# A change to a kernel

A Trainium2 kernel in raw Bass. Each change is traced through the code before it is run; then its result is given, and at the end why.

## The inputs

From the reference program:

~~~python
kernel_name = 'mk_macaron_d1_jaxref_r8_dd4d49'
~~~

The reference program's inputs, by name, type and shape:

~~~text
L0_attn_X: float32 [16, 256, 128]
L0_attn_Wq: float32 [2048, 128]
L0_attn_Wk: float32 [2048, 128]
L0_attn_Wv: float32 [2048, 128]
L0_attn_Wo: float32 [128, 2048]
L0_attn_lambda_q1: float32 [8, 128]
L0_attn_lambda_k1: float32 [8, 128]
L0_attn_lambda_q2: float32 [8, 128]
L0_attn_lambda_k2: float32 [8, 128]
L0_attn_rms_scale: float32 [256]
L0_ffn_gamma: float32 [128]
L0_ffn_wq: float32 [1024, 128]
L0_ffn_keys: float32 [8, 32, 2, 64]
L0_ffn_table_down: float32 [8192, 128]
L0_ffn_table_up: float32 [8192, 128]
~~~

## The kernel

This version passes the check below. Parts that the changes do not touch are left out, as marked.

~~~python
import math
from contextlib import ExitStack
import concourse.bass as bass
from concourse import mybir
F32 = mybir.dt.float32
BF16 = mybir.dt.bfloat16
ALU = mybir.AluOpType
ACT = mybir.ActivationFunctionType
AX = mybir.AxisListType
P = 128
HEADS = 8
DIM_HEAD = 128
KEYS = 32
EXPERTS = KEYS * KEYS
TOPK = 16
EPS = 1e-5
NORM_FLOOR = 1e-12
LAMBDA_INIT = 0.8 - 0.6 * math.exp(-0.3 * 1)
LOWEST = -3.0e38
BLOCKS = [(0, 1, 16), (1, 1, 8), (2, 2, 5), (4, 4, 3), (8, 8, 1)]
# ... lines 21 to 27 stand in the diff
    def __add__(self, k):
        return Count(self.j, self.a, self.b + k)
    def __sub__(self, k):
        return self + (-k)
    def __mul__(self, k):
        return Count(self.j, self.a * k, self.b * k)
    def odd(self):
        assert self.a % 2 == 0
        return self.b % 2
    def value(self):
        if isinstance(self.j, int):
            return self.a * self.j + self.b
        return self.j * self.a + self.b if self.a else self.b
def reach(engine, sem, count):
    v = count.value() if isinstance(count, Count) else count
    if not isinstance(v, int) or v > 0:
        engine.wait_ge(sem, v)
def build(nc, x, wq16, keysT, gamma, wq_a, wk_a, wv_a, wvT, woT, rms, lam_q, lam_k, downT, up,
# ... lines 46 to 51 left out
    with ctx:
        def sb(name, shape, dt=F32):
            return ctx.enter_context(nc.sbuf_tensor(name, shape, dt))
        def ps(name, shape):
            return ctx.enter_context(nc.psum_tensor(name, shape, F32))
        def sem(name):
            return ctx.enter_context(nc.semaphore(name))
# ... lines 59 to 63 left out
        down = sb("down", [P, EXPERTS])
        up_sb = sb("up_sb", [P, EXPERTS // P, P])
        select_f = sb("select_f", [P, EXPERTS])
        select_sb = sb("select_sb", [P, EXPERTS], BF16)
        ident_sb = sb("ident_sb", [P, P])
        ident_b = sb("ident_b", [P, P], BF16)
        ones = sb("ones", [P, P])
        wqa_sb = sb("wqa_sb", [P, 2 * HEADS, P])
        wka_sb = sb("wka_sb", [P, 2 * HEADS, P])
        wva_sb = sb("wva_sb", [P, 2 * HEADS, P])
        woT_sb = sb("woT_sb", [P, 2 * HEADS, P])
        rms_sb = sb("rms_sb", [P, 2])
        m_sb = sb("m_sb", [P, 2 * HEADS, P])
        wn_sb = sb("wn_sb", [P, HEADS, 3 * P])
        lamq_sb = sb("lamq_sb", [P, 2 * HEADS])
        lamk_sb = sb("lamk_sb", [P, 2 * HEADS])
        lam_prod = sb("lam_prod", [P, 2 * HEADS])
        lam_exp = sb("lam_exp", [P, 2, HEADS])
        neg_lam = sb("neg_lam", [P, HEADS])
        z = sb("z", [P, P])
        zT = sb("zT", [P, 2, P])
        sim = sb("sim", [P, 2, 2 * HEADS, KEYS])
        high_mid = sb("high_mid", [P, HEADS, 2, 2 * KEYS], BF16)
        rest_mid = sb("rest_mid", [P, HEADS, 2 * KEYS])
        low = sb("low", [P, HEADS, 2 * KEYS], BF16)
        high_midT = sb("high_midT", [P, 2, HEADS, P], BF16)
        lowT = sb("lowT", [P, 2, HEADS // 2, P], BF16)
        stats = sb("stats", [P, 6])
        meanvar = sb("meanvar", [P, 2])
        scale = sb("scale", [P, 3])
# ... lines 94 to 106 left out
        bias = sb("bias", [P, 2, HEADS])
        e_buf = sb("e_buf", [P, 2, EXPERTS])
        w_buf = sb("w_buf", [P, 2, EXPERTS])
        p_acc = sb("p_acc", [P, 2, EXPERTS])
        act_h = sb("act_h", [P, 2, EXPERTS])
        g_buf = sb("g_buf", [P, EXPERTS])
        gT = sb("gT", [P, EXPERTS])
# ... lines 114 to 117 left out
        r_sb = sb("r_sb", [P, 2, P])
        xl = sb("xl", [P, 2, P])
        xlT = sb("xlT", [P, 2 * P])
        t_sb = sb("t_sb", [P, 4 * P])
        row_max = sb("row_max", [P, 4])
# ... lines 123 to 129 stand in the diff
        yT = sb("yT", [P, 2 * P])
        squares = sb("squares", [P, 2, 2 * P])
        sq_sum = sb("sq_sum", [P, 2])
        inv_a = sb("inv_a", [P, 2])
        inv_b = sb("inv_b", [P, 2])
        mean_sq = sb("mean_sq", [P, 2])
# ... lines 136 to 145 stand in the diff
        consts_in = sem("consts_in")
        att_w_in = sem("att_w_in")
        lam_in = sem("lam_in")
        ones_set = sem("ones_set")
        consts_b = sem("consts_b")
# ... lines 151 to 153 left out
        lam_mm = sem("lam_mm")
# ... lines 155 to 163 left out
        z_ready = sem("z_ready")
        zT_mm = sem("zT_mm")
        zT_ready = sem("zT_ready")
        sim_mm = sem("sim_mm")
        sim_ready = sem("sim_ready")
# ... lines 169 to 176 stand in the diff
        z_ln_ready = sem("z_ln_ready")
        bias_ready = sem("bias_ready")
        h_mm = sem("h_mm")
        gelu_done = sem("gelu_done")
        scores_ready = sem("scores_ready")
# ... lines 182 to 185 left out
        gT_mm = sem("gT_mm")
        gT_ready = sem("gT_ready")
        out_mm = sem("out_mm")
        x_updated = sem("x_updated")
# ... lines 190 to 193 left out
        xlT_ready = sem("xlT_ready")
        t_mm = sem("t_mm")
        t_ready = sem("t_ready")
        att_scores = sem("att_scores")
        neg_max_ready = sem("neg_max_ready")
        att_exp = sem("att_exp")
        a_ready = sem("a_ready")
        aT_mm = sem("aT_mm")
        aT_ready = sem("aT_ready")
# ... lines 203 to 208 stand in the diff
        att_added = sem("att_added")
        vector_step = sem("vector_step")
        stored = sem("stored")
        block = ctx.enter_context(nc.Block())
        def tile_of(n):
# ... lines 214 to 223 left out
        def steps_of(j):
            if isinstance(j, int):
                if j <= 0:
                    return [(k, Count(0, 0, 2 * (j + 1) + k)) for k in range(2)]
                if j >= BATCHES - 1:
                    return [(k, Count(0, 0, LAST - 3 + 2 * (j - BATCHES + 1) + k)) for k in range(2)]
            return [(k, Count(j, 4, k)) for k in range(STEPS)]
        RUNS = [(0, 1), (2, 3), (4, LAST - 4), (LAST - 3, LAST - 2), (LAST - 1, LAST)]
        def in_run(n, d):
            if not isinstance(n.j, int):
                return True
            first, last = next(run for run in RUNS if run[0] <= n.value() <= run[1])
            return first <= n.value() + d <= last
        def attention_stages(j, units):
            if isinstance(j, int) and not 0 <= j < BATCHES:
                return [[] for _ in range(units)]
            todo = [[] for _ in range(32)]
# ... lines 241 to 247 stand in the diff
            if units == 32:
                return todo
            return [todo[2 * u] + todo[2 * u + 1] for u in range(units)]
        def all_rounds(engine, one_round):
            for j in range(-1, LOOP[0]):
# ... lines 253 to 258 left out
        def _(sp):
# ... lines 260 to 262 left out
            sp.dma_start(ident_sb[:, :], ident).then_inc(consts_in, 16)
            sp.dma_start(x_all[:, 0:4, :], x[:, 0:4, :]).then_inc(x_in, 16)
            sp.dma_start(select_f[:, :], select).then_inc(consts_in, 16)
            sp.dma_start(down[:, :], downT).then_inc(tables_in, 16)
            sp.dma_start(up_sb[:, :, :], up).then_inc(tables_in, 16)
# ... lines 268 to 271 left out
            sp.dma_start(wva_sb[:, :, :], wv_a).then_inc(att_w_in, 16)
            sp.dma_start(woT_sb[:, :, :], woT).then_inc(att_w_in, 16)
            sp.dma_start(rms_sb[:, :], rms).then_inc(att_w_in, 16)
            sp.dma_start(wn_sb[:, :, 0:2 * P], wvT).then_inc(att_w_in, 16)
            sp.dma_start(x_all[:, 4:TILES, :], x[:, 4:TILES, :]).then_inc(x_in, 16)
            with sp.Fori(0, BATCHES - 2) as b:
                sp.wait_ge(x_updated, b * 4 + 8)
                sp.dma_start(out[:, bass.ds(b * 2, 2), :], x_all[:, bass.ds(b * 2, 2), :]).then_inc(stored, 16)
            for b in range(BATCHES - 2, BATCHES):
                sp.wait_ge(x_updated, LAST + 1 - 2 * (BATCHES - 1 - b))
                sp.dma_start(out[:, 2 * b:2 * b + 2, :], x_all[:, 2 * b:2 * b + 2, :]).then_inc(stored, 16)
            sp.wait_ge(stored, 16 * BATCHES)
# ... lines 284 to 293 stand in the diff
                    half = slice(q * 512, (q + 1) * 512)
                    mm(s_ps[:, h % 2, half], high_midT[:, n.odd(), h, :], select_sb[:, half],
                       start=True, stop=False)
                for q in range(2):
                    half = slice(q * 512, (q + 1) * 512)
                    last = mm(s_ps[:, h % 2, half], lowT[r:r + 64, n.odd(), h // 2, :],
                              select_sb[r:r + 64, half], start=False, stop=True)
# ... lines 301 to 382 stand in the diff
                last = mm(misc[:, g * KEYS:(g + 1) * KEYS], wq16_sb[:, p * HEADS + h, :], keys_sb[:, g, :],
                          start=True, stop=True)
# ... lines 385 to 391 stand in the diff
                          start=True, stop=True)
# ... lines 393 to 401 stand in the diff
            pe.wait_ge(consts_b, 2)
            pe.wait_ge(tables_in, 32)
            pe.wait_ge(w_sim_ready, 2)
            pe.wait_ge(lam_exped, 1)
            pe.wait_ge(m_ready, 1)
            def begin(n):
# ... lines 408 to 415 stand in the diff
                stages = attention_stages(j, UNITS * len(steps))
                if isinstance(j, int) and j == 0:
                    pe.wait_ge(n_ready, 1)
# ... lines 419 to 444 stand in the diff
        def _(act):
            go = nc.scalar.activation
            def head_exp(n, h):
                g = n * UNITS + h
                if h == 0:
                    reach(act, bias_ready, n + 1)
                reach(act, scores_ready, g + 1)
                go(e_buf[:, h % 2, :], s_ps[:, h % 2, :], ACT.Exp,
                   bias=bias[:, n.odd(), h:h + 1]).then_inc(exp_done, 1)
            def copy_zT(m):
                reach(act, zT_mm, m + 1)
                go(zT[:, m.odd(), :], misc[:, 0:P], ACT.Copy).then_inc(zT_ready, 1)
            def copy_sim(m):
                reach(act, sim_mm, m + 1)
# ... lines 459 to 473 stand in the diff
            def best_ln(m):
                reach(act, z_sum_ready, m + 1)
                go(z_ln[:, :], z_sum[:, :], ACT.Ln).then_inc(z_ln_ready, 1)
            def attention(stage, j, h):
# ... lines 478 to 527 stand in the diff
            def one_round(j):
                steps = steps_of(j)
                stages = attention_stages(j, UNITS * len(steps))
                for k, n in steps:
                    if not in_run(n, -1):
                        begin(n)
                    for u in range(UNITS):
                        if u == 6 and in_run(n, 1):
                            best_exp(n + 1)
                        if u == 7 and in_run(n, 1):
                            best_ln(n + 1)
                        if u < UNITS - 1:
# ... lines 540 to 549 stand in the diff
                            copy_gT(n - 1)
                        if u == 4 and in_run(n, 2):
                            copy_zT(n + 2)
# ... lines 553 to 561 stand in the diff
        @block.gpsimd
        def _(pool):
            pool.memset(ones[:, :], 1.0).then_inc(ones_set, 1)
            pool.memset(minus_half[:, :], -0.5).then_inc(half_set, 1)
# ... lines 566 to 568 left out
            def z_scale(m):
                reach(pool, var_ready, m + 1)
                inverse_root(scale[:, 2:3], scale[:, 1:2]).then_inc(scale_ready, 1)
            def parts(m):
                reach(pool, high_ready, m + 1)
                scores = sim[:, m.odd(), :, :].rearrange("p (h a) k -> p h (a k)", a=2)
                nc.gpsimd.tensor_tensor(rest_mid[:, :, :], scores, high_mid[:, :, 0, :],
                                        ALU.subtract).then_inc(parts_step, 1)
                nc.gpsimd.tensor_tensor(high_mid[:, :, 1, :], scores, high_mid[:, :, 0, :],
                                        ALU.subtract).then_inc(parts_step, 1)
                reach(pool, parts_step, m * 2 + 2)
                nc.gpsimd.tensor_tensor(low[:, :, :], rest_mid[:, :, :], high_mid[:, :, 1, :],
                                        ALU.subtract).then_inc(parts_ready, 1)
            def attention(stage, j, h):
                a = Count(j, HEADS, h or 0)
# ... lines 584 to 590 stand in the diff
                steps = steps_of(j)
                stages = attention_stages(j, UNITS * len(steps))
                for k, n in steps:
                    if not in_run(n, -1):
                        z_scale(n)
                        z_scale(n + 1)
                        parts(n)
                    for h in range(UNITS):
                        added = n * (UNITS - 1) + (h - 1)
                        if h:
                            reach(pool, mask_done, n * UNITS + h + 1)
                            reach(pool, head_added, added)
                            nc.gpsimd.tensor_tensor(p_acc[:, n.odd(), :], p_acc[:, n.odd(), :],
                                                    w_buf[:, added.odd(), :],
                                                    ALU.add).then_inc(head_added, 1)
                        if h == 2 and in_run(n, 2):
                            z_scale(n + 2)
                        if h == 2 and in_run(n, 1):
                            parts(n + 1)
# ... lines 610 to 617 stand in the diff
        @block.vector
        def _(dve):
            v = nc.vector
            made = [0]
            def step(ins):
                ins.then_inc(vector_step, 1)
                made[0] += 1
                return made[0]
            def use(number):
                dve.wait_ge(vector_step, number)
# ... lines 628 to 635 left out
            def variance(m):
                use(step(v.bn_stats(out=stats[:, :], in_=x_rows(tile_of(m)))))
                use(step(v.bn_aggr(out=meanvar[:, :], in_=stats[:, :])))
                use(step(v.tensor_scalar(scale[:, 0:1], meanvar[:, 1:2], EPS, NORM_FLOOR ** 2 / P,
                                         ALU.add, ALU.mult)))
                v.tensor_tensor(scale[:, 1:2], meanvar[:, 1:2], scale[:, 0:1], ALU.max).then_inc(var_ready, 1)
            def normalize(m):
                reach(dve, scale_ready, m + 1)
                reach(dve, zT_mm, m)
                v.tensor_scalar(z[:, :], x_rows(tile_of(m)), meanvar[:, 0:1], scale[:, 2:3],
                                ALU.subtract, ALU.mult).then_inc(z_ready, 1)
            def sort_scores(m, heads):
                groups = [(h, p) for h in heads for p in range(2)]
                done = [step(v.max(top[:, h, p, 0:8], sim[:, m.odd(), 2 * h + p, :])) for h, p in groups]
                for i, (h, p) in enumerate(groups):
                    use(done[i])
                    done[i] = step(v.match_replace(out=rest[:, 2 * h + p, :], in_to_replace=top[:, h, p, 0:8],
                                                   in_values=sim[:, m.odd(), 2 * h + p, :], imm_value=LOWEST))
                for i, (h, p) in enumerate(groups):
                    use(done[i])
                    done[i] = step(v.max(top[:, h, p, 8:16], rest[:, 2 * h + p, :]))
                return done[-1]
            def candidates(sorted_at):
                use(sorted_at)
                at = 0
                for a0, rows, cols in BLOCKS:
# ... lines 662 to 665 left out
                    done = step(v.tensor_tensor(o, xs, ys, ALU.add))
                    at += rows * cols
                return done
            def sort_candidates(heads, made_at):
                use(made_at)
                done = [step(v.max(best[:, h, 0:8], cands[:, h, :])) for h in heads]
                for i, h in enumerate(heads):
                    use(done[i])
                    done[i] = step(v.match_replace(out=cands_a[:, h, :], in_to_replace=best[:, h, 0:8],
                                                   in_values=cands[:, h, :], imm_value=LOWEST))
                for i, h in enumerate(heads):
                    use(done[i])
                    done[i] = step(v.max(best[:, h, 8:16], cands_a[:, h, :]))
                for i, h in enumerate(heads):
                    use(done[i])
                    done[i] = step(v.match_replace(out=cands_b[:, h, :], in_to_replace=best[:, h, 8:16],
                                                   in_values=cands_a[:, h, :], imm_value=LOWEST))
                return done[-1]
            def threshold(m, sorted_at):
                use(sorted_at)
# ... lines 686 to 688 left out
                use(step(v.reduce_max(next_best[:, :], cands_b[:, :, :], AX.X)))
                use(step(v.tensor_tensor(next_best[:, :], next_best[:, :], best[:, :, TOPK - 1], ALU.add)))
                return step(v.tensor_scalar(thr[:, m.odd(), :], next_best[:, :], 0.5, None, ALU.mult))
            def sum_best(m):
                reach(dve, best_e_ready, m + 1)
                v.reduce_sum(z_sum[:, :], best_e[:, :, :], AX.X).then_inc(z_sum_ready, 1)
            def head_bias(m):
                reach(dve, z_ln_ready, m + 1)
                v.scalar_tensor_tensor(bias[:, m.odd(), :], z_ln[:, :], -1.0, best[:, :, 0],
                                       ALU.mult, ALU.subtract).then_inc(bias_ready, 1)
            def mask(n, h):
                g = n * UNITS + h
                reach(dve, exp_done, g + 1)
                if h == 0:
                    reach(dve, g_ready, n - 1)
                    dst = p_acc[:, n.odd(), :]
                else:
                    added = n * (UNITS - 1) + (h - 1)
                    reach(dve, head_added, added - 1)
                    dst = w_buf[:, added.odd(), :]
                v.scalar_tensor_tensor(dst, s_ps[:, h % 2, :], thr[:, n.odd(), h:h + 1],
                                       e_buf[:, h % 2, :], ALU.is_ge, ALU.mult).then_inc(mask_done, 1)
# ... lines 711 to 717 stand in the diff
                    reach(dve, x_updated, n - 1 if in_run(n, -1) else n)
                    done = [step(v.bn_stats(out=astats[:, q, :], in_=x_rows(j * 2 + q))) for q in range(2)]
                    for q in range(2):
                        use(done[q])
                        done[q] = step(v.bn_aggr(out=ameanvar[:, q, :], in_=astats[:, q, :]))
                    use(done[1])
                    v.tensor_scalar(avar[:, :], ameanvar[:, :, 1], EPS, None, ALU.add).then_inc(avar_ready, 1)
                elif stage == "normalize":
                    reach(dve, ascale_ready, Count(j, 1, 1))
                    reach(dve, yT_mm, a)
                    for q in range(2):
# ... lines 729 to 760 stand in the diff
                                                      ALU.mult, ALU.add)
                    last.then_inc(att_added, 1)
            dve.wait_ge(consts_in, 32)
            v.tensor_copy(select_sb[:, :], select_f[:, :]).then_inc(consts_b, 1)
            v.tensor_copy(ident_b[:, :], ident_sb[:, :]).then_inc(consts_b, 1)
            dve.wait_ge(lam_in, 32)
            v.tensor_tensor(lam_prod[:, :], lamq_sb[:, :], lamk_sb[:, :], ALU.mult).then_inc(lam_mul, 1)
            dve.wait_ge(w_sim_mm, 1)
            v.tensor_scalar(w_sim[:, :], misc[:, 0:512], gamma_sb[:, 0:1], None, ALU.mult).then_inc(w_sim_ready, 1)
            dve.wait_ge(tables_in, 32)
            v.tensor_scalar(down[:, :], down[:, :], gamma_sb[:, 0:1], None, ALU.mult).then_inc(w_sim_ready, 1)
            dve.wait_ge(lam_exped, 1)
            v.scalar_tensor_tensor(neg_lam[:, :], lam_exp[:, 1, :], -LAMBDA_INIT, lam_exp[:, 0, :],
                                   ALU.add, ALU.subtract)
            dve.wait_ge(att_w_in, 96)
            for e in range(2):
                wo_half = woT_sb[:, :, :].rearrange("p (h e) d -> p e h d", e=2)[:, e]
                last = v.tensor_scalar(wo_half, wo_half, rms_sb[:, e:e + 1], 1.0 - LAMBDA_INIT,
                                       ALU.mult, ALU.mult)
            last.then_inc(wo_scaled, 1)
            dve.wait_ge(x_in, 32)
            def begin(n):
# ... lines 783 to 785 left out
                reach(dve, sim_ready, n + 1)
# ... lines 787 to 791 left out
            def one_round(j):
                steps = steps_of(j)
                stages = attention_stages(j, UNITS * len(steps))
                for k, n in steps:
                    if k == 0:
                        reach(dve, att_added, Count(j, HEADS, 0))
                    if not in_run(n, -1):
                        begin(n)
                    more = in_run(n, 1)
# ... lines 801 to 806 stand in the diff
                                sorted_at = sort_scores(n + 1, (2 * u, 2 * u + 1))
                            elif u == 4:
                                cands_at = candidates(sorted_at)
                                sorted_at = sort_candidates(range(0, 4), cands_at)
                            elif u == 5:
                                sorted_at = sort_candidates(range(4, 8), cands_at)
                                threshold(n + 1, sorted_at)
                            elif u == 6:
                                sum_best(n + 1)
                            elif u == 7:
# ... lines 817 to 828 stand in the diff
            restart()
            all_rounds(dve, one_round)
def kernel(**inputs):
    import numpy as np
# ... lines 833 to 836 left out
    X = i["L0_attn_X"]
    batches, seq, d = X.shape
    tiles = batches * seq // P
    split = lambda w: w.reshape(2 * HEADS, P, -1).transpose(1, 0, 2)
    col = np.arange(EXPERTS)
    row = np.arange(KEYS)[:, None]
    select = np.concatenate([col[None] // KEYS == row, col[None] % KEYS == row] * 2).astype(np.float32)
    arrays = {
        "x": X.reshape(tiles, P, d).transpose(1, 0, 2),
# ... lines 846 to 851 left out
        "wvT": i["L0_attn_Wv"].T.reshape(P, HEADS, 2 * DIM_HEAD),
# ... lines 853 to 856 left out
        "downT": i["L0_ffn_table_down"][:EXPERTS].T,
        "up": i["L0_ffn_table_up"][:EXPERTS].reshape(EXPERTS // P, P, d).transpose(1, 0, 2),
# ... lines 859 to 869 left out
~~~

## The check

Each version is built for the chip and then run in the instruction-level simulator with its race detector on. The run must end, and the outputs must be finite and agree with the reference within bounds. A version can fail by a data race, a semaphore race, a deadlock, NaN or inf, wrong values, a read of memory that it has not written, or a refusal by the build. The simulator fills memory that was never written with NaN and refuses most reads of bytes that still belong to an earlier tile. The race detector takes semaphore waits and drains, with what follows from them, as order. Queue order serves between TensorE's matmuls and transposes, except in the row-tile case below; on another engine it does not order a compute instruction's write after an earlier compute instruction's read, whatever the distance. It also counts as data races, when nothing orders them, two engines on one PSUM bank and 32-partition quadrant, reads included; two matmuls from different row tiles of one tiling mode into one bank and quadrant; and two Pool instructions in which different Q7 cores both read or both write the same 16 partitions, the cores being counted from each operand's start partition. A wait on an engine's compute instruction covers its earlier compute instructions. Most reads of SBUF or PSUM bytes last written under another tensor's name are refused, padding included.

## Change 1, to the kernel above

~~~diff
--- before.py
+++ after.py
@@ -21,7 +21,8 @@
 CANDS = sum(r * c for _, r, c in BLOCKS)
 UNITS = 8
 STEPS = 4
-HEAD_START = [2, 5, 9, 12, 16, 19, 23, 26]
+HEAD_START = [2, 5, 8, 11, 15, 18, 21, 24]
+ATT_STAGES = 8
 class Count:
     def __init__(self, j, a, b):
         self.j, self.a, self.b = j, a, b
@@ -123,7 +124,7 @@
         neg_max = sb("neg_max", [P, 4])
         e_att = sb("e_att", [P, 4, 2 * P])
         z_att = sb("z_att", [P, 2, 2])
-        rz_att = sb("rz_att", [P, 2, 2])
+        rz_att = sb("rz_att", [P, 2, 2, 2])
         mix = sb("mix", [P, 2])
         a_att = sb("a_att", [P, 2, 2 * P])
         aT = sb("aT", [P, 2, 2 * P])
@@ -136,10 +137,10 @@
         inv_rms = sb("inv_rms", [P, 2])
         out_scale = sb("out_scale", [P, 2])
         s_ps = ps("s_ps", [P, 2, EXPERTS])
-        misc = ps("misc", [P, 1024])
+        misc = ps("misc", [P, 512])
         misc_b = misc[:, :].bitcast(BF16)
-        att_ps = ps("att_ps", [P, 2, 512])
-        bank_b, bank_a = att_ps[:, 0, :], att_ps[:, 1, :]
+        att_s = ps("att_s", [P, 2, 512])
+        att_m = ps("att_m", [P, 512])
         x_in = sem("x_in")
         sim_w_in = sem("sim_w_in")
         tables_in = sem("tables_in")
@@ -169,8 +170,10 @@
         high_ready = sem("high_ready")
         parts_step = sem("parts_step")
         parts_ready = sem("parts_ready")
-        simT_mm = sem("simT_mm")
-        simT_ready = sem("simT_ready")
+        highT_mm = sem("highT_mm")
+        highT_ready = sem("highT_ready")
+        lowT_mm = sem("lowT_mm")
+        lowT_ready = sem("lowT_ready")
         best_d_ready = sem("best_d_ready")
         best_e_ready = sem("best_e_ready")
         z_sum_ready = sem("z_sum_ready")
@@ -203,6 +206,8 @@
         yT_mm = sem("yT_mm")
         yT_ready = sem("yT_ready")
         o_mm = sem("o_mm")
+        r_mm = sem("r_mm")
+        r_ready = sem("r_ready")
         sq_ready = sem("sq_ready")
         mean_sq_ready = sem("mean_sq_ready")
         inv_rms_ready = sem("inv_rms_ready")
@@ -241,7 +246,7 @@
             todo[0].append(("variance", None))
             todo[1].append(("normalize", None))
             for h in reversed(range(HEADS)):
-                for s in range(6):
+                for s in range(ATT_STAGES):
                     todo[HEAD_START[h] + s].append((s, h))
             for at in todo:
                 at.reverse()
@@ -284,10 +289,20 @@
         @block.tensor
         def _(pe):
             mm = nc.tensor.matmul
+            misc_reader = [None]
+            att_m_reader = [None]
+            def misc_free(reader):
+                if misc_reader[0]:
+                    reach(pe, *misc_reader[0])
+                misc_reader[0] = reader
+            def att_m_free(reader):
+                if att_m_reader[0]:
+                    reach(pe, *att_m_reader[0])
+                att_m_reader[0] = reader
             def sum_scores(n, h):
                 g = n * UNITS + h
                 if h == 0:
-                    reach(pe, simT_ready, n + 1)
+                    reach(pe, lowT_ready, n + 1)
                 reach(pe, mask_done, g - 1)
                 r = 64 * (h % 2)
                 for q in range(2):
@@ -301,82 +316,94 @@
                 last.then_inc(scores_ready, 1)
             def z_transpose(m):
                 reach(pe, z_ready, m + 1)
+                misc_free((zT_ready, m + 1))
                 nc.tensor.transpose(misc[:, 0:P], z[:, :], ident_sb[:, :]).then_inc(zT_mm, 1)
             def similarities(m):
-                reach(pe, zT_ready, m + 1)
+                misc_free((sim_ready, m + 1))
                 mm(misc[:, 0:512], zT[:, m.odd(), :], w_sim[:, :], start=True, stop=True).then_inc(sim_mm, 1)
-            def parts_transpose(m, updates, sims):
+            def high_transpose(m):
                 reach(pe, parts_ready, m + 1)
-                reach(pe, x_updated, updates)
-                reach(pe, sim_ready, sims)
+                misc_free((highT_ready, m + 1))
                 for h in range(HEADS):
-                    nc.tensor.transpose(misc_b[:, 1024 + h * P:1024 + (h + 1) * P],
-                                        high_mid[:, h, :, :].rearrange("p a k -> p (a k)"), ident_b[:, :])
+                    last = nc.tensor.transpose(misc_b[:, h * P:(h + 1) * P],
+                                               high_mid[:, h, :, :].rearrange("p a k -> p (a k)"), ident_b[:, :])
+                last.then_inc(highT_mm, 1)
+            def low_transpose(m):
+                misc_free((lowT_ready, m + 1))
                 for c in range(HEADS // 2):
                     last = nc.tensor.transpose(misc_b[:, c * P:(c + 1) * P],
                                                low[:, 2 * c:2 * c + 2, :].rearrange("p a k -> p (a k)"),
                                                ident_b[:, :])
-                last.then_inc(simT_mm, 1)
-            def expert_inputs(n):
-                if in_run(n, 1):
-                    reach(pe, sim_ready, n + 2)
-                reach(pe, simT_ready, n + 1)
-                for q in range(2):
-                    last = mm(misc[:, q * 512:(q + 1) * 512], zT[:, n.odd(), :],
-                              down[:, q * 512:(q + 1) * 512], start=True, stop=True)
-                last.then_inc(h_mm, 1)
-            def g_transpose(m, gelus):
+                last.then_inc(lowT_mm, 1)
+            def expert_inputs(n, q):
+                misc_free((gelu_done, n * 2 + q + 1))
+                mm(misc[:, :], zT[:, n.odd(), :], down[:, q * 512:(q + 1) * 512],
+                   start=True, stop=True).then_inc(h_mm, 1)
+            def g_transpose(m, q):
                 reach(pe, g_ready, m + 1)
-                reach(pe, gelu_done, gelus)
-                for c in range(EXPERTS // P):
-                    last = nc.tensor.transpose(misc[:, c * P:(c + 1) * P], g_buf[:, c * P:(c + 1) * P],
-                                               ident_sb[:, :])
+                misc_free((gT_ready, m * 2 + q + 1))
+                for c in range(4):
+                    e = q * 512 + c * P
+                    last = nc.tensor.transpose(misc[:, c * P:(c + 1) * P], g_buf[:, e:e + P], ident_sb[:, :])
                 last.then_inc(gT_mm, 1)
             def expert_outputs(m):
-                reach(pe, gT_ready, m + 1)
+                misc_free((x_updated, m + 1))
                 for c in range(EXPERTS // P):
-                    last = mm(misc[:, 512:640], gT[:, c * P:(c + 1) * P], up_sb[:, c, :],
+                    last = mm(misc[:, 0:P], gT[:, c * P:(c + 1) * P], up_sb[:, c, :],
                               start=(c == 0), stop=(c == EXPERTS // P - 1))
                 last.then_inc(out_mm, 1)
             def attention(stage, j, h):
                 a = Count(j, HEADS, h or 0)
                 if stage == "normalize":
                     reach(pe, xl_ready, Count(j, 1, 1))
-                    reach(pe, sq_ready, a)
+                    att_m_reader[0] = (r_ready, a)
+                    att_m_free((xlT_ready, Count(j, 1, 1)))
                     for s in range(2):
-                        last = nc.tensor.transpose(bank_a[:, s * P:(s + 1) * P], xl[:, s, :], ident_sb[:, :])
+                        last = nc.tensor.transpose(att_m[:, s * P:(s + 1) * P], xl[:, s, :], ident_sb[:, :])
                     last.then_inc(xlT_mm, 1)
                 elif stage == 0:
                     reach(pe, xlT_ready, Count(j, 1, 1))
-                    reach(pe, sq_ready, a)
+                    att_m_free((t_ready, a + 1))
                     for b in range(2):
-                        last = mm(bank_a[:, b * 256:(b + 1) * 256], m_sb[:, 2 * h + b, :], xlT[:, :],
+                        last = mm(att_m[:, b * 256:(b + 1) * 256], m_sb[:, 2 * h + b, :], xlT[:, :],
                                   start=True, stop=True)
                     last.then_inc(t_mm, 1)
                 elif stage == 1:
                     reach(pe, t_ready, a + 1)
-                    for q, bank in enumerate((bank_b, bank_a)):
+                    reach(pe, att_exp, a)
+                    for q in range(2):
                         for b in range(2):
-                            last = mm(bank[:, b * 256:(b + 1) * 256], t_sb[:, b * 256 + q * P:b * 256 + (q + 1) * P],
-                                      xlT[:, :], start=True, stop=True)
+                            last = mm(att_s[:, q, b * 256:(b + 1) * 256],
+                                      t_sb[:, b * 256 + q * P:b * 256 + (q + 1) * P], xlT[:, :],
+                                      start=True, stop=True)
                     last.then_inc(att_scores, 1)
-                elif stage == 2:
+                elif stage == 3:
                     reach(pe, a_ready, a + 1)
+                    att_m_free((aT_ready, a + 1))
                     for k in range(2):
                         for q in range(2):
-                            last = nc.tensor.transpose(bank_b[:, k * 256 + q * P:k * 256 + (q + 1) * P],
+                            last = nc.tensor.transpose(att_m[:, k * 256 + q * P:k * 256 + (q + 1) * P],
                                                        a_att[:, q, k * P:(k + 1) * P], ident_sb[:, :])
                     last.then_inc(aT_mm, 1)
-                elif stage == 3:
+                elif stage == 4:
                     reach(pe, aT_ready, a + 1)
+                    att_m_free((yT_ready, a + 1))
                     for k in range(2):
-                        last = mm(bank_a[:, 0:256], xl[:, k, :], aT[:, k, :], start=(k == 0), stop=(k == 1))
+                        last = mm(att_m[:, 0:256], xl[:, k, :], aT[:, k, :], start=(k == 0), stop=(k == 1))
                     last.then_inc(yT_mm, 1)
+                elif stage == 5:
                     reach(pe, yT_ready, a + 1)
-                    for q, bank in enumerate((bank_b, bank_a)):
-                        last = mm(bank[:, 0:3 * P], yT[:, q * P:(q + 1) * P], wn_sb[:, h, :],
+                    att_m_free((sq_ready, a + 1))
+                    for q in range(2):
+                        last = mm(att_m[:, q * 256:(q + 1) * 256], yT[:, q * P:(q + 1) * P], wn_sb[:, h, 0:256],
                                   start=True, stop=True)
                     last.then_inc(o_mm, 1)
+                elif stage == 6:
+                    att_m_free((r_ready, a + 1))
+                    for q in range(2):
+                        last = mm(att_m[:, q * P:(q + 1) * P], yT[:, q * P:(q + 1) * P], wn_sb[:, h, 256:384],
+                                  start=True, stop=True)
+                    last.then_inc(r_mm, 1)
             pe.wait_ge(sim_w_in, 48)
             for g in range(2 * HEADS):
                 h, p = g // 2, g % 2
@@ -385,7 +412,7 @@
             last.then_inc(w_sim_mm, 1)
             pe.wait_ge(lam_mul, 1)
             pe.wait_ge(ones_set, 1)
-            mm(misc[:, 512:512 + 2 * HEADS], ones[:, :], lam_prod[:, :], start=True, stop=True).then_inc(lam_mm, 1)
+            mm(att_m[:, 0:2 * HEADS], ones[:, :], lam_prod[:, :], start=True, stop=True).then_inc(lam_mm, 1)
             pe.wait_ge(att_w_in, 96)
             for g in range(2 * HEADS):
                 last = mm(s_ps[:, g // 8, (g % 8) * P:(g % 8 + 1) * P], wqa_sb[:, g, :], wka_sb[:, g, :],
@@ -393,9 +420,8 @@
             last.then_inc(m_mm, 1)
             pe.wait_ge(wo_scaled, 1)
             for h in range(HEADS):
-                bank = (bank_a, bank_b)[h // 4]
                 for e in range(2):
-                    last = mm(bank[:, (h % 4) * P:(h % 4 + 1) * P], wva_sb[:, 2 * h + e, :],
+                    last = mm(att_s[:, h // 4, (h % 4) * P:(h % 4 + 1) * P], wva_sb[:, 2 * h + e, :],
                               woT_sb[:, 2 * h + e, :], start=(e == 0), stop=(e == 1))
             last.then_inc(n_mm, 1)
             pe.wait_ge(consts_in, 32)
@@ -408,8 +434,8 @@
                 for m in (n, n + 1):
                     z_transpose(m)
                     similarities(m)
-                    reach(pe, sim_ready, m + 1)
-                parts_transpose(n, n, n + 2)
+                high_transpose(n)
+                low_transpose(n)
                 sum_scores(n, 0)
             def one_round(j):
                 steps = steps_of(j)
@@ -419,26 +445,33 @@
                 for k, n in steps:
                     if not in_run(n, -1):
                         begin(n)
+                    misc_reader[0] = (lowT_ready, n + 1)
                     for u in range(UNITS):
                         if u < UNITS - 1:
                             sum_scores(n, u + 1)
                         elif in_run(n, 1):
                             sum_scores(n + 1, 0)
+                        for stage, h in stages[k * UNITS + u]:
+                            attention(stage, j, h)
                         if u == 0:
-                            expert_inputs(n)
+                            expert_inputs(n, 0)
+                            expert_inputs(n, 1)
                         if u == 2 and in_run(n, -1):
-                            g_transpose(n - 1, n + 1)
+                            g_transpose(n - 1, 0)
+                            g_transpose(n - 1, 1)
+                        if u == 3 and in_run(n, -1):
                             expert_outputs(n - 1)
                         if u == 4 and in_run(n, 2):
                             z_transpose(n + 2)
                         if u == 5 and in_run(n, 2):
                             similarities(n + 2)
                         if u == 5 and in_run(n, 1):
-                            parts_transpose(n + 1, n, n + 3 if in_run(n, 2) else n + 2)
-                        for stage, h in stages[k * UNITS + u]:
-                            attention(stage, j, h)
+                            high_transpose(n + 1)
+                        if u == 6 and in_run(n, 1):
+                            low_transpose(n + 1)
                     if not in_run(n, 1):
-                        g_transpose(n, n + 1)
+                        g_transpose(n, 0)
+                        g_transpose(n, 1)
                         expert_outputs(n)
             all_rounds(pe, one_round)
         @block.scalar
@@ -459,15 +492,27 @@
                 go(sim[:, m.odd(), :, :].rearrange("p g k -> p (g k)"), misc[:, 0:512],
                    ACT.Copy).then_inc(sim_ready, 1)
             def high_part(m, transposed):
-                reach(act, simT_mm, transposed)
+                reach(act, highT_mm, transposed)
                 reach(act, sim_ready, m + 1)
                 go(high_mid[:, :, 0, :], sim[:, m.odd(), :, :].rearrange("p (h a) k -> p h (a k)", a=2),
                    ACT.Copy).then_inc(high_ready, 1)
-            def copy_partsT(m):
-                reach(act, simT_mm, m + 1)
-                go(lowT[:, m.odd(), :, :].rearrange("p c t -> p (c t)"), misc_b[:, 0:512], ACT.Copy)
-                go(high_midT[:, m.odd(), :, :].rearrange("p h t -> p (h t)"), misc_b[:, 1024:2048],
-                   ACT.Copy).then_inc(simT_ready, 1)
+            def copy_highT(m):
+                reach(act, highT_mm, m + 1)
+                go(high_midT[:, m.odd(), :, :].rearrange("p h t -> p (h t)"), misc_b[:, :],
+                   ACT.Copy).then_inc(highT_ready, 1)
+            def copy_lowT(m):
+                reach(act, lowT_mm, m + 1)
+                go(lowT[:, m.odd(), :, :].rearrange("p c t -> p (c t)"), misc_b[:, 0:512],
+                   ACT.Copy).then_inc(lowT_ready, 1)
+            def gelu(n):
+                for q in range(2):
+                    reach(act, h_mm, n * 2 + q + 1)
+                    go(act_h[:, n.odd(), q * 512:(q + 1) * 512], misc[:, :], ACT.Gelu).then_inc(gelu_done, 1)
+                act.preload_act_table_set("natural_log_exp_and_others")
+            def copy_gT(m):
+                for q in range(2):
+                    reach(act, gT_mm, m * 2 + q + 1)
+                    go(gT[:, q * 512:(q + 1) * 512], misc[:, :], ACT.Copy).then_inc(gT_ready, 1)
             def best_exp(m):
                 reach(act, best_d_ready, m + 1)
                 go(best_e[:, :, :], best_d[:, :, :], ACT.Exp).then_inc(best_e_ready, 1)
@@ -478,50 +523,51 @@
                 a = Count(j, HEADS, h or 0)
                 if stage == "normalize":
                     reach(act, xlT_mm, Count(j, 1, 1))
-                    go(xlT[:, :], bank_a[:, 0:256], ACT.Copy).then_inc(xlT_ready, 1)
+                    go(xlT[:, :], att_m[:, 0:256], ACT.Copy).then_inc(xlT_ready, 1)
                 elif stage == 0:
                     reach(act, t_mm, a + 1)
-                    go(t_sb[:, :], bank_a, ACT.Copy).then_inc(t_ready, 1)
-                elif stage == 1:
+                    go(t_sb[:, :], att_m[:, :], ACT.Copy).then_inc(t_ready, 1)
+                elif stage == 2:
                     reach(act, neg_max_ready, a + 1)
-                    for q, bank in enumerate((bank_b, bank_a)):
-                        for b in range(2):
-                            c = 2 * q + b
-                            last = go(e_att[:, c, :], bank[:, b * 256:(b + 1) * 256], ACT.Exp,
-                                      bias=neg_max[:, c:c + 1], scale=DIM_HEAD ** -0.5,
-                                      accum_out=z_att[:, q, b:b + 1])
+                    for c in range(4):
+                        q, b = c // 2, c % 2
+                        last = go(e_att[:, c, :], att_s[:, q, b * 256:(b + 1) * 256], ACT.Exp,
+                                  bias=neg_max[:, c:c + 1], scale=DIM_HEAD ** -0.5,
+                                  accum_out=z_att[:, q, b:b + 1])
                     last.then_inc(att_exp, 1)
-                elif stage == 2:
+                elif stage == 3:
                     reach(act, aT_mm, a + 1)
-                    go(aT[:, :, :].rearrange("p k q -> p (k q)"), bank_b, ACT.Copy).then_inc(aT_ready, 1)
-                elif stage == 3:
+                    go(aT[:, :, :].rearrange("p k q -> p (k q)"), att_m[:, :], ACT.Copy).then_inc(aT_ready, 1)
+                elif stage == 4:
                     reach(act, yT_mm, a + 1)
-                    go(yT[:, :], bank_a[:, 0:256], ACT.Copy).then_inc(yT_ready, 1)
+                    go(yT[:, :], att_m[:, 0:256], ACT.Copy).then_inc(yT_ready, 1)
+                elif stage == 5:
                     reach(act, o_mm, a + 1)
-                    for q, bank in enumerate((bank_b, bank_a)):
-                        go(squares[:, q, :], bank[:, 0:256], ACT.Square, accum_out=sq_sum[:, q:q + 1])
+                    for q in range(2):
+                        last = go(squares[:, q, :], att_m[:, q * 256:(q + 1) * 256], ACT.Square,
+                                  accum_out=sq_sum[:, q:q + 1])
+                    last.then_inc(sq_ready, 1)
+                elif stage == 6:
+                    reach(act, r_mm, a + 1)
                     reach(act, att_added, a)
-                    go(r_sb[:, :, :], att_ps[:, :, 256:384], ACT.Copy).then_inc(sq_ready, 1)
+                    go(r_sb[:, :, :].rearrange("p q d -> p (q d)"), att_m[:, 0:256], ACT.Copy).then_inc(r_ready, 1)
             act.preload_act_table_set("natural_log_exp_and_others")
             act.wait_ge(lam_mm, 1)
-            go(lam_exp[:, :, :].rearrange("p b h -> p (b h)"), misc[:, 512:512 + 2 * HEADS],
+            go(lam_exp[:, :, :].rearrange("p b h -> p (b h)"), att_m[:, 0:2 * HEADS],
                ACT.Exp).then_inc(lam_exped, 1)
             act.wait_ge(m_mm, 1)
             go(m_sb[:, :, :].rearrange("p g d -> p (g d)"), s_ps[:, :, :].rearrange("p s e -> p (s e)"),
                ACT.Copy).then_inc(m_ready, 1)
             act.wait_ge(n_mm, 1)
-            go(wn_sb[:, 0:4, 2 * P:3 * P], bank_a.rearrange("p (h d) -> p h d", h=4), ACT.Copy)
-            go(wn_sb[:, 4:8, 2 * P:3 * P], bank_b.rearrange("p (h d) -> p h d", h=4),
+            go(wn_sb[:, :, 2 * P:3 * P], att_s[:, :, :].rearrange("p b (h d) -> p (b h) d", h=4),
                ACT.Copy).then_inc(n_ready, 1)
-            def copy_gT(m):
-                reach(act, gT_mm, m + 1)
-                go(gT[:, :], misc[:, :], ACT.Copy).then_inc(gT_ready, 1)
             def begin(n):
                 for m in (n, n + 1):
                     copy_zT(m)
                     copy_sim(m)
                 high_part(n, n)
-                copy_partsT(n)
+                copy_highT(n)
+                copy_lowT(n)
                 best_exp(n)
                 best_ln(n)
                 head_exp(n, 0)
@@ -540,10 +586,10 @@
                             head_exp(n, u + 1)
                         elif in_run(n, 1):
                             head_exp(n + 1, 0)
+                        for stage, h in stages[k * UNITS + u]:
+                            attention(stage, j, h)
                         if u == 0:
-                            reach(act, h_mm, n + 1)
-                            go(act_h[:, n.odd(), :], misc[:, :], ACT.Gelu).then_inc(gelu_done, 1)
-                            act.preload_act_table_set("natural_log_exp_and_others")
+                            gelu(n)
                         if u == 1 and in_run(n, 1):
                             high_part(n + 1, n + 1)
                         if u == 2 and in_run(n, -1):
@@ -553,9 +599,9 @@
                         if u == 5 and in_run(n, 2):
                             copy_sim(n + 2)
                         if u == 5 and in_run(n, 1):
-                            copy_partsT(n + 1)
-                        for stage, h in stages[k * UNITS + u]:
-                            attention(stage, j, h)
+                            copy_highT(n + 1)
+                        if u == 6 and in_run(n, 1):
+                            copy_lowT(n + 1)
                     if not in_run(n, 1):
                         copy_gT(n)
             all_rounds(act, one_round)
@@ -584,7 +630,7 @@
                 if stage == "variance":
                     reach(pool, avar_ready, Count(j, 1, 1))
                     inverse_root(ascale[:, :], avar[:, :]).then_inc(ascale_ready, 1)
-                elif stage == 4:
+                elif stage == 6:
                     reach(pool, mean_sq_ready, a + 1)
                     inverse_root(inv_rms[:, :], mean_sq[:, :]).then_inc(inv_rms_ready, 1)
             def one_round(j):
@@ -610,8 +656,8 @@
                         for stage, head in stages[k * UNITS + h]:
                             attention(stage, j, head)
                     reach(pool, head_added, (n + 1) * (UNITS - 1))
-                    reach(pool, gelu_done, n + 1)
-                    reach(pool, gT_mm, n)
+                    reach(pool, gelu_done, (n + 1) * 2)
+                    reach(pool, gT_mm, n * 2)
                     nc.gpsimd.tensor_tensor(g_buf[:, :], p_acc[:, n.odd(), :], act_h[:, n.odd(), :],
                                             ALU.mult).then_inc(g_ready, 1)
             all_rounds(pool, one_round)
@@ -711,7 +757,7 @@
             def finish(m):
                 reach(dve, out_mm, m + 1)
                 xt = x_rows(tile_of(m))
-                v.scalar_tensor_tensor(xt, misc[:, 512:640], 0.5, xt, ALU.mult, ALU.add).then_inc(x_updated, 1)
+                v.scalar_tensor_tensor(xt, misc[:, 0:P], 0.5, xt, ALU.mult, ALU.add).then_inc(x_updated, 1)
             def attention(stage, j, h, n):
                 a = Count(j, HEADS, h or 0)
                 if stage == "variance":
@@ -729,32 +775,31 @@
                         last = v.tensor_scalar(xl[:, q, :], x_rows(j * 2 + q), ameanvar[:, q, 0:1],
                                                ascale[:, q:q + 1], ALU.subtract, ALU.mult)
                     last.then_inc(xl_ready, 1)
-                elif stage == 1:
+                elif stage == 2:
                     reach(dve, att_scores, a + 1)
-                    for q, bank in enumerate((bank_b, bank_a)):
-                        done = step(v.reduce_max(row_max[:, 2 * q:2 * q + 2],
-                                                 bank.rearrange("p (b k) -> p b k", b=2), AX.X))
-                    use(done)
+                    use(step(v.reduce_max(row_max[:, :],
+                                          att_s[:, :, :].rearrange("p q (b k) -> p (q b) k", b=2), AX.X)))
                     v.tensor_scalar(neg_max[:, :], row_max[:, :], -DIM_HEAD ** -0.5, None,
                                     ALU.mult).then_inc(neg_max_ready, 1)
-                elif stage == 2:
+                elif stage == 3:
                     reach(dve, att_exp, a + 1)
-                    use(step(v.reciprocal(rz_att[:, :, :], z_att[:, :, :])))
+                    use(step(v.reciprocal(rz_att[:, h % 2, :, :], z_att[:, :, :])))
                     use(step(v.scalar_tensor_tensor(mix[:, :], z_att[:, :, 0], neg_lam[:, h:h + 1],
-                                                    rz_att[:, :, 1], ALU.mult, ALU.mult)))
+                                                    rz_att[:, h % 2, :, 1], ALU.mult, ALU.mult)))
                     for q in range(2):
                         last = v.scalar_tensor_tensor(a_att[:, q, :], e_att[:, 2 * q + 1, :], mix[:, q:q + 1],
                                                       e_att[:, 2 * q, :], ALU.mult, ALU.add)
                     last.then_inc(a_ready, 1)
-                elif stage == 4:
+                elif stage == 6:
                     reach(dve, sq_ready, a + 1)
-                    use(step(v.tensor_tensor(inv_a[:, :], sq_sum[:, :], rz_att[:, :, 0], ALU.mult)))
+                    use(step(v.tensor_tensor(inv_a[:, :], sq_sum[:, :], rz_att[:, h % 2, :, 0], ALU.mult)))
                     use(step(v.scalar_tensor_tensor(inv_b[:, :], inv_a[:, :], 1.0 / (2 * DIM_HEAD),
-                                                    rz_att[:, :, 0], ALU.mult, ALU.mult)))
+                                                    rz_att[:, h % 2, :, 0], ALU.mult, ALU.mult)))
                     v.tensor_scalar(mean_sq[:, :], inv_b[:, :], EPS, None, ALU.add).then_inc(mean_sq_ready, 1)
-                elif stage == 5:
+                elif stage == 7:
                     reach(dve, inv_rms_ready, a + 1)
-                    use(step(v.tensor_tensor(out_scale[:, :], inv_rms[:, :], rz_att[:, :, 0], ALU.mult)))
+                    reach(dve, r_ready, a + 1)
+                    use(step(v.tensor_tensor(out_scale[:, :], inv_rms[:, :], rz_att[:, h % 2, :, 0], ALU.mult)))
                     for q in range(2):
                         xt = x_rows(j * 2 + q)
                         last = v.scalar_tensor_tensor(xt, r_sb[:, q, :], out_scale[:, q:q + 1], xt,
@@ -801,6 +846,8 @@
                     for u in range(UNITS):
                         if u == 0 and more:
                             reach(dve, sim_ready, n + 2)
+                        for stage, h in stages[k * UNITS + u]:
+                            attention(stage, j, h, n)
                         mask(n, u)
                         if more:
                             if u < 4:
@@ -817,12 +864,10 @@
                                 head_bias(n + 1)
                         if u == 2 and in_run(n, 2):
                             variance(n + 2)
-                        if u == 4 and in_run(n, 2):
+                        if u == 3 and in_run(n, 2):
                             normalize(n + 2)
                         if u == 4 and in_run(n, -1):
                             finish(n - 1)
-                        for stage, h in stages[k * UNITS + u]:
-                            attention(stage, j, h, n)
                     if not more:
                         finish(n)
                 restart()
~~~

### Trace

1. Hunks in order.
 - HEAD_START becomes [2,5,8,11,15,18,21,24] and ATT_STAGES is 8.
 - rz_att gains a parity dimension.
 - PSUM: misc shrinks to 512 columns, and att_ps splits into att_s (2 banks) and att_m (1 bank).
 - Semaphores: simT_* becomes highT_* and lowT_*; r_mm and r_ready are new.
 - PE: reader-tracking waits for misc and att_m; the transposes, expert inputs and g transposes split; attention moves ahead of the expert work in each unit.
 - ACT: matching copies, a split gelu, and attention moved earlier.
 - Pool: inverse root at stage 6; counts for gelu_done and gT_mm doubled.
 - DVE: stages renumbered, attention moved ahead of `mask(n, u)`, and normalize moved to u == 3.

2. PSUM space. s_ps is 2 x 1024 fp32 = 4 banks, misc 1, att_s 2, att_m 1, for 8 of 8. misc_b spans 1024 bf16, and the 8 high transposes use 8 x 128 = 1024. The low ones use 512. All fit.

3. Slot table. Head 7 runs slots 24..31, inside 32. Head 0 has slots 2..9, head 1 has 5..12, head 2 has 8..15. Lists are appended from head 7 down and reversed, so slot 8 reads (6,h0), (3,h1), (0,h2).

4. Is att_m overwritten before its ACT copy? Normalize sets the reader `(r_ready, a)` with a = 8j, and every later stage waits on the previous reader before it writes. At slot 8, r of h0 waits for the reader left by slot 7, which is sq_ready 1. Then aT of h1 waits r_ready 1, and t of h2 waits aT_ready 2. ACT reads in the same order. Before that, the lambda product in att_m is read before lam_exped 1, on which PE waits. Closed.

5. misc chain. A step starts with reader (lowT_ready, n+1), the last user of step n-1 or of begin. Gelu halves are counted 2n+1 and 2n+2, and gT halves 2m+1 and 2m+2. expert_outputs waits for both halves through the last reader, and the next user waits x_updated m+1. For n = 2, gelu_done must reach 5 and 6, and Pool asks for (n+1)*2 = 6. These agree.

6. att_s: stage 1 waits att_exp a, and that exp followed neg_max_ready, so the row maximum was read too. Closed for both readers.

7. Is rz_att or sq_sum reused too soon? Parity h % 2 is rewritten at HEAD_START[h+2]+3, at least HEAD_START[h]+9, after the last use at +7. All of its readers are followed by `use(step(...))`. For sq_sum, stage 5 of head h+1 follows a_ready of head h+1, which DVE issues after stage 6 of head h (both in slot +6, h first). out_scale is rewritten after r_ready, whose ACT copy waited `att_added, a`. No race here.

8. Now the moved attention on DVE. Which round shapes exist? `steps_of(0)` with an int j gives two steps, n = 2 and 3, so `attention_stages(0, 16)` returns `todo[2 * u] + todo[2 * u + 1]`. Two slots therefore share one unit, and attention is live because 0 <= 0 < BATCHES. The printed PE line `if isinstance(j, int) and j == 0` and RUNS entry (2, 3) both match such a round. LOOP is left out, but those lines fix j = 0 as an int round.

9. Units of j = 0, n = 2. Unit 0 has variance and normalize; DVE normalize waits ascale_ready, and Pool at h = 0 skips the mask wait because of `if h:`. It proceeds. Unit 1 has h0 s0 and s1. Unit 2 has s2, then s3 with h1 s0. ACT's head_exp(2,3) there needs sum_scores(2,3), which needs mask_done 16+2 = 18, meaning mask(2,1), already issued. DVE s3 gets att_exp. Unit 3 has h0 s4, h0 s5, h1 s1 and h1 s2: att_scores comes from PE in the same unit, and PE's own waits are met by ACT. It proceeds.

10. Unit 4 holds slots 8 and 9: (6,h0), (3,h1), (0,h2), (7,h0), (4,h1), (1,h2). The DVE order after the change is `attention(stage, j, h, n)` for the whole list, then `mask(n, u)`. DVE does stage 6 for h0 and raises mean_sq_ready to 1, then stage 3 for h1. It then reaches stage 7 for h0: `reach(dve, inv_rms_ready, a + 1)`, a wait for 1.

11. Who raises inv_rms_ready to 1? Pool's stage 6 for h0, in Pool's unit h = 4 list. Its unit begins `if h: reach(pool, mask_done, n * UNITS + h + 1)`, which is 2*8+4+1 = 21, and its attention loop comes after the addition. mask_done has one increment per mask: masks up to (2,3) give 20. The 21st is mask(2,4), which sits on DVE behind stage 7.

12. Can anything else release it? mask_done is incremented only in `mask`, and inv_rms_ready only in Pool's stage 6. Pool's queue is in order at the wait, so stage 6 cannot pass it. DVE likewise stays at its wait. The cycle is DVE stage 7 -> Pool inverse root -> mask_done 21 -> DVE mask(2,4) -> DVE stage 7. No data or timing alters it.

13. Does the 32-unit round share it? There stage 6 is in slot 8 and stage 7 in slot 9, separate units. DVE issues every mask that Pool awaits up to slot 8 before stage 7, so Pool is released. Only the compressed rounds put both in one unit, and j = 0 comes first.

14. Remaining places. normalize at u == 3 needs scale_ready from Pool's h == 2, and variance was at u == 2, so it follows. The new operands are legal: ACT and DVE read PSUM, and Pool touches only SBUF. wn_sb's third part is written by one copy from both att_s banks in head order, as the matmuls place them.

15. Forecast: the buffer and bank handovers traced hold, while the DVE reorder closes a wait cycle with Pool in the first attention round at n = 2, unit 4. That cycle is met on every schedule, so the run should stop there with DVE and Pool waiting on each other.

Verdict before the run: it deadlocks (chance of passing: 4 in 100).

### Result

The version deadlocked.

~~~text
DeadlockException: Deadlock detected!
simulate(): machine quiescent with 25 timeline(s) still parked — deadlock:
  core 0 I-10710: parked on SemWait { wait: SyncWait { sync_type: semaphore, id: 148, ant_name: Some("x_updated"), wait_mode: sem_ge_reg, wait_value: None, wait_reg: Some("SP_tmp_76") }, receive_overhead_ns: 0 }
  core 0 I-3242: parked on SemWait { wait: SyncWait { sync_type: semaphore, id: 140, ant_name: Some("scores_ready"), wait_mode: sem_ge_imm, wait_value: Some(23), wait_reg: None }, receive_overhead_ns: 8 }
  core 0 I-447: parked on SemWait { wait: SyncWait { sync_type: semaphore, id: 142, ant_name: Some("mask_done"), wait_mode: sem_ge_imm, wait_value: Some(21), wait_reg: None }, receive_overhead_ns: 29 }
[cut]
~~~

## Trying a fix

Steps 10 to 12 found it: Pool, and also PE for score 22, need mask_done 21; ACT lacks scores_ready 23; SP's x_updated is downstream; the rest is cut. Moving only mask leaves stage 7 on r_ready, behind ACT's head_exp(3, 0), awaiting head_bias; attention must follow both.

~~~diff
--- before.py
+++ after.py
@@ -847,6 +847,4 @@
                         if u == 0 and more:
                             reach(dve, sim_ready, n + 2)
-                        for stage, h in stages[k * UNITS + u]:
-                            attention(stage, j, h, n)
                         mask(n, u)
                         if more:
@@ -869,4 +867,6 @@
                         if u == 4 and in_run(n, -1):
                             finish(n - 1)
+                        for stage, h in stages[k * UNITS + u]:
+                            attention(stage, j, h, n)
                     if not more:
                         finish(n)
~~~

With attention last in each DVE unit, mask(2, 4) releases Pool before stage 7 waits, and head_bias(3) releases ACT before head 2's stage 7 needs r_ready. PE and ACT keep their early attention; DVE's earlier work in a unit needs none of their later work from that unit. No count or space changes. The remaining risk is a race in the new bank handovers, which the deadlock hid; those traced are ordered. Chance of passing: 84 in 100.

The patched version passed the check.

The pass confirms that attention placed last in each DVE unit removes the wait cycles; no version that moved only `mask` was run, and the patched version was not run on a chip. It cures the fault but gives up the change's early DVE attention. "attention must follow both" is too strong: Pool's attention could instead precede its mask wait, and ACT's unit 7 attention could precede `head_exp(n + 1, 0)`.

## Why change 1 failed

The deciding rule comes from the code: each queue stops at its wait, and each increment sits behind the other's wait. The second cycle, which no run showed, follows the same rule: ACT's stage 6 sits behind a wait for `bias_ready`. A chip would hang too. In the earlier passing kernel DVE ran `mask(n, u)` and `head_bias(n + 1)` before its attention, which protected the later attention of Pool and ACT.

The trace in hindsight. The forecast was right, and steps 8 to 12 decided it. The printed lines of the message show the waits for `mask_done` 21 and `scores_ready` 23, but not DVE's wait for `inv_rms_ready`; that one is read from the code, and the pass of the patched version agrees with it. The message also settles that the compressed round is reached, which step 8 inferred with LOOP left out. Step 7 is false in "both in slot +6, h first": for heads 3 and 4 the starts are 11 and 15, so stage 3 of head 4 is in slot 18, which is head 3's +7; DVE still issues it after stage 6 of head 3. Step 14 passed over the second cycle, between ACT's `head_exp(3, 0)` and DVE's stage 7 of head 2 in unit 7; the patched version does not have it.

To carry over. When one engine's work moves ahead of a signal that other engines await, check the order on each of those engines, in the compressed rounds that put producer and consumer stages in one unit as well as in the full ones.
